# A change to a kernel

A Trainium2 kernel in Tile for eight cores. Each change is traced through the code before it is run; then its result is given, and at the end why.

## The inputs

From the reference program:

~~~python
kernel_name = 'mk_flamingo_gated_d1_seqx_r8_868bf6'
~~~

The reference program's inputs, by name, type and shape, before any split over the cores:

~~~text
x: bfloat16 [4, 256, 256]
ctx_512: bfloat16 [4, 256, 64]
g_xattn: bfloat16 [1]
g_ffn: bfloat16 [1]
L0_xattn_W_k: bfloat16 [64, 64]
L0_xattn_b_k: bfloat16 [64]
L0_xattn_ln_gamma: bfloat16 [256]
L0_xattn_ln_beta: bfloat16 [256]
L0_ffn_router_w: bfloat16 [256, 8]
L0_ffn_w1: bfloat16 [8, 256, 1024]
L0_ffn_w2: bfloat16 [8, 512, 256]
L0_ffn_w_gate: bfloat16 [256, 1024]
L0_ffn_w_up: bfloat16 [256, 1024]
L0_ffn_w_down: bfloat16 [1024, 256]
~~~

## The kernel

This version passes the check below.

~~~python
import struct
import concourse.bass as bass
import concourse.tile as tile
from concourse import mybir
from concourse.libnrt import PhysicalAddress, get_dma_mask_from_physical, logical_to_physical_core_id
BF = mybir.dt.bfloat16
F32 = mybir.dt.float32
I32 = mybir.dt.int32
ACT = mybir.ActivationFunctionType
ALU = mybir.AluOpType
AX = mybir.AxisListType
ENG = mybir.EngineType
C = 96
def input_shard_spec():
    batch = ("core_a", "core_b")
    return {
        "x": (batch, None, None),
        "ctx_512": (batch, None, None),
        "L0_ffn_w1": ("hbm", None, None),
        "L0_ffn_w2": ("hbm", None, None),
        "L0_ffn_w_gate": (None, "hbm"),
        "L0_ffn_w_up": (None, "hbm"),
        "L0_ffn_w_down": ("hbm", None),
    }
def kernel(tc, ins, outs):
    nc = tc.nc
    out = outs[0]
    with (
        tc.sbuf_pool(name="cst", bufs=1) as cst,
        tc.sbuf_pool(name="wk", bufs=2) as wk,
        tc.psum_pool(name="ps", bufs=1) as ps,
        tc.manual_schedule(engines={ENG.Activation, ENG.DVE, ENG.PE, ENG.Pool}),
    ):
        V, S, PE, GP = nc.vector, nc.scalar, nc.tensor, nc.gpsimd
        def sbt(name, shape, dt=F32):
            return cst.tile(shape, dt, name=name)
        def pst(tag, shape, dt=F32, bufs=2):
            return ps.tile(shape, dt, tag=tag, name="p" + tag, bufs=bufs)
        ctx_sb = sbt("ctx_sb", [128, 2, 64], BF)
        x_sb = [sbt(f"x_sb{t}", [128, 256], BF) for t in range(2)]
        wk_sb = sbt("wk_sb", [64, 64], BF)
        gam = sbt("gam", [128, 256], BF)
        bet = sbt("bet", [128, 256], BF)
        rw = sbt("rw", [128, 2, 8], BF)
        gx = sbt("gx", [128, 1], BF)
        gf = sbt("gf", [128, 1], BF)
        wg = sbt("wg", [128, 2, 512], BF)
        wu = sbt("wu", [128, 2, 512], BF)
        wd = sbt("wd", [128, 4, 256], BF)
        w1 = [sbt(f"w1_{e}", [128, 2, 1024], BF) for e in range(4)]
        w2 = [sbt(f"w2_{e}", [128, 4, 256], BF) for e in range(4)]
        nc.sync.dma_start(out=ctx_sb[:], in_=ins["ctx_512"][0].rearrange("(t p) d -> p t d", p=128))
        GP.dma_start(out=wk_sb[:], in_=ins["L0_xattn_W_k"][:, :])
        for t in range(2):
            nc.sync.dma_start(out=x_sb[t][:], in_=ins["x"][0, t * 128:t * 128 + 128, :])
        nc.sync.dma_start(out=gam[:], in_=ins["L0_xattn_ln_gamma"][:].unsqueeze(0).to_broadcast([128, 256]))
        nc.sync.dma_start(out=gx[:], in_=ins["g_xattn"][:].unsqueeze(0).to_broadcast([128, 1]))
        nc.sync.dma_start(out=bet[:], in_=ins["L0_xattn_ln_beta"][:].unsqueeze(0).to_broadcast([128, 256]))
        nc.sync.dma_start(out=gf[:], in_=ins["g_ffn"][:].unsqueeze(0).to_broadcast([128, 1]))
        nc.sync.dma_start(out=wg[:], in_=ins["L0_ffn_w_gate"].rearrange("(k p) f -> p k f", p=128))
        nc.sync.dma_start(out=wu[:], in_=ins["L0_ffn_w_up"].rearrange("(k p) f -> p k f", p=128))
        for e in range(4):
            nc.sync.dma_start(out=w1[e][:], in_=ins["L0_ffn_w1"][e].rearrange("(k p) f -> p k f", p=128))
            nc.sync.dma_start(out=w2[e][:], in_=ins["L0_ffn_w2"][e].rearrange("(k p) f -> p k f", p=128))
            if e == 0:
                nc.sync.dma_start(out=wd[:], in_=ins["L0_ffn_w_down"].rearrange("(k p) f -> p k f", p=128))
        cm = sbt("cm", [128, 128], BF)
        idb = sbt("idb", [128, 128], BF)
        idh = sbt("idh", [128, 128], BF)
        tri = sbt("tri", [128, 128], BF)
        ones = sbt("ones", [128, 512], BF)
        one = ones[:, 0:128]
        iot = sbt("iot", [128, C], BF)
        e5 = sbt("e5", [128, 1])
        V.memset(e5[:], 1e-5)
        S.preload_act_table_set("natural_log_exp_and_others")
        V.memset(idb[:], 0.0)
        V.memset(cm[:], 1.0 / 256)
        GP.affine_select(out=idb[:], in_=idb[:], pattern=[[-1, 128]], base=0, channel_multiplier=1, compare_op=ALU.not_equal, fill=1.0)
        V.memset(ones[:], 1.0)
        V.tensor_scalar(idh[:], idb[:], 0.5, None, ALU.mult)
        par = GP.partition_id() % 2
        GP.dma_start(out=rw[:, :, 0:4], in_=ins["L0_ffn_router_w"][:, bass.ds(par * 4, 4)].rearrange("(k p) e -> p k e", p=128))
        GP.dma_start(out=rw[:, :, 4:8], in_=ins["L0_ffn_router_w"][:, bass.ds(4 - par * 4, 4)].rearrange("(k p) e -> p k e", p=128))
        GP.affine_select(out=tri[:], in_=one, pattern=[[1, 128]], base=0, channel_multiplier=-1, compare_op=ALU.is_gt, fill=0.0)
        GP.iota(iot[:], pattern=[[1, C]], base=0, channel_multiplier=0, allow_small_or_imprecise_dtypes=True)
        def pair(name, w, dt=F32):
            return sbt(name, [128, 2, w], dt)
        s6, mv, cx, nm1, xc = pair("s6", 6), pair("mv", 2), pair("cx", 1), pair("nm1", 1), pair("xc", 256)
        sq, v, lv, q = pair("sq", 256, BF), pair("v", 1), pair("lv", 1), pair("q", 1)
        L, nm, ex, sm = pair("L", 256), pair("nm", 1), pair("ex", 256, BF), pair("sm", 1)
        rs, rt, x1c, lx = pair("rs", 1), pair("rt", 1), pair("x1c", 256, BF), pair("lx", 8)
        hn = [sbt(f"hn{t}", [128, 256], BF) for t in range(2)]
        v2, r2 = pair("v2", 1), pair("r2", 1)
        drt, eT = pair("drt", 128, BF), [sbt(f"eT{t}", [128, 2, 128], BF) for t in range(2)]
        l, m8, mk, mb, pm = pair("l", 8), pair("m8", 8), pair("mk", 4, BF), pair("mb", 4), pair("pm", 4, BF)
        av, dl, th, mh, g2 = pair("av", 1), pair("dl", 4), pair("th", 4), pair("mh", 4), pair("g2", 4, BF)
        hT = sbt("hT", [128, 2, 256], BF)
        xT = sbt("xT", [128, 2, 256], BF)
        cT = sbt("cT", [64, 256], BF)
        cc_sb = sbt("cc_sb", [128, 2, 64], BF)
        G = sbt("G", [64, 64], BF)
        M1 = sbt("M1", [128, 256], BF)
        Mg = sbt("Mg", [128, 256], BF)
        uT = [sbt(f"uT{t}", [128, 128], BF) for t in range(2)]
        cs = sbt("cs", [128, 8])
        eg, eg1, er, tgx, tgf = (sbt(n, [128, 1]) for n in ("eg", "eg1", "er", "tgx", "tgf"))
        cf = sbt("cf", [1, 1])
        part = [sbt(f"part{t}", [128, 256], BF) for t in range(2)]
        every = sbt("every", [128, 4, 512], BF)
        o_sb = [sbt(f"o_sb{t}", [128, 256], BF) for t in range(2)]
        op = [ps.tile([128, 256], F32, name=f"op{t}") for t in range(2)]
        def warm(n, w=512):
            for _ in range(n):
                PE.matmul(dmy[:, 0:w], lhsT=one, rhs=ones[:, 0:w], start=True, stop=True, skip_group_check=True)
        for z in (M1, Mg, *uT):
            V.memset(z[64:128, :], 0.0)
        pmn = pst("u", [128, 65])
        for k in range(2):
            PE.matmul(pmn[:, 0:64], lhsT=cm[:], rhs=ctx_sb[:, k, :], start=(k == 0), stop=(k == 1))
        for k in range(2):
            PE.matmul(pmn[0:64, 64:65], lhsT=ctx_sb[:, k, :], rhs=cm[:, 0:1], start=(k == 0), stop=(k == 1))
        pcT = pst("g", [64, 256], BF)
        for k in range(2):
            PE.transpose(pcT[:, k * 128:k * 128 + 128], ctx_sb[:, k, :], idb[:])
        V.tensor_tensor(cc_sb[:], ctx_sb[:], pmn[:, 0:64].unsqueeze(1).to_broadcast([128, 2, 64]), ALU.subtract)
        V.tensor_scalar(cT[:], pcT[:], pmn[0:64, 64:65], None, ALU.subtract)
        px = [pst("s", [128, 2, 128], BF) for t in range(2)]
        for t in range(2):
            for k in range(2):
                PE.transpose(px[t][:, k, :], x_sb[t][:, k * 128:k * 128 + 128], idb[:])
            S.copy(xT[:, :, t * 128:t * 128 + 128], px[t][:])
            if t == 0:
                pG = pst("g", [64, 64])
                PE.matmul(pG[:], lhsT=wk_sb[:], rhs=wk_sb[:], start=True, stop=True)
                V.tensor_copy(G[:], pG[:])
            V.bn_stats(s6[:, t, :], x_sb[t][:])
        pu = [pst("u", [64, 128]) for t in range(2)]
        pM = pst("g", [64, 256])
        def u_T(t):
            for k in range(2):
                PE.matmul(pu[t][:], lhsT=cc_sb[:, k, :], rhs=xT[:, k, t * 128:t * 128 + 128], start=(k == 0), stop=(k == 1))
            V.tensor_copy(uT[t][0:64, :], pu[t][:])
        PE.matmul(pM[:], lhsT=G[:], rhs=cT[:], start=True, stop=True)
        u_T(0)
        S.copy(M1[0:64, :], pM[:])
        S.activation(eg[:], gx[:], ACT.Exp, scale=2.0)
        sM = [pst("s", [128, 256]) for t in range(2)]
        sG = [pst("g", [128, 256]) for t in range(2)]
        u_T(1)
        for t in range(2):
            V.bn_aggr(mv[:, t, :], s6[:, t, :])
        V.tensor_scalar(cx[:], mv[:, :, 1:2], 1e-5, 256e-6, ALU.add, ALU.mult)
        V.tensor_tensor(Mg[0:64, :], pM[:], gam[0:64, :], ALU.mult)
        for t in range(2):
            PE.matmul(sM[t][:], lhsT=uT[t][:], rhs=M1[:], start=True, stop=True)
        for t in range(2):
            PE.matmul(op[t][:], lhsT=idh[:], rhs=x_sb[t][:], start=True, stop=False, skip_group_check=True)
        for t in range(2):
            PE.matmul(sG[t][:], lhsT=uT[t][:], rhs=Mg[:], start=True, stop=True)
        dmy = pst("u", [128, 512])
        V.tensor_scalar(eg1[:], eg[:], 1.0, None, ALU.add)
        V.reciprocal(er[:], eg1[:])
        V.tensor_scalar(tgx[:], er[:], -2.0, 1.0, ALU.mult, ALU.add)
        V.scalar_tensor_tensor(nm1[:], tgx[:].unsqueeze(1).to_broadcast([128, 2, 1]), -1.0 / 256, mv[:, :, 0:1], ALU.mult, ALU.subtract)
        for t in range(2):
            GP.tensor_scalar(xc[:, t, :], x_sb[t][:], nm1[:, t, :], 1.0, ALU.add, ALU.mult)
        for t in range(2):
            S.activation(sq[:, t, :], sM[t][:], ACT.Square, scale=1.0 / 16, accum_out=v[:, t, :])
            S.activation(lv[:, t, :], v[:, t, :], ACT.Ln, bias=cx[:, t, :])
            S.activation(q[:, t, :], lv[:, t, :], ACT.Exp, scale=-0.5)
        warm(3)
        plg = pst("s", [128, 64])
        plx = pst("u", [128, 24])
        for t in range(2):
            V.scalar_tensor_tensor(L[:, t, :], sG[t][:], q[:, t, :], bet[:], ALU.mult, ALU.add)
            V.tensor_reduce(nm[:, t, :], L[:, t, :], axis=AX.X, op=ALU.max, negate=True)
            S.activation(ex[:, t, :], L[:, t, :], ACT.Exp, bias=nm[:, t, :], accum_out=sm[:, t, :])
        warm(1, 384)
        peT = [pst("g", [128, 2, 128], BF) for t in range(2)]
        for t in range(2):
            for k in range(2):
                PE.transpose(peT[t][:, k, :], ex[:, t, k * 128:k * 128 + 128], idb[:])
            warm(1)
            if t == 0:
                S.copy(eT[0][:], peT[0][:])
                for k in range(2):
                    PE.matmul(plx[:, 0:8], lhsT=one, rhs=rw[:, k, :], start=(k == 0), stop=(k == 1))
                for t_ in range(2):
                    for k in range(2):
                        PE.matmul(plx[:, 8 + 8 * t_:16 + 8 * t_], lhsT=xT[:, k, t_ * 128:t_ * 128 + 128], rhs=rw[:, k, :], start=(k == 0), stop=(k == 1))
        for t in range(2):
            V.reciprocal(rs[:, t, :], sm[:, t, :])
            if t == 1:
                V.tensor_copy(cs[:], plx[:, 0:8])
            V.tensor_tensor(rt[:, t, :], tgx[:], rs[:, t, :], ALU.mult)
            if t == 1:
                V.tensor_copy(eT[1][:], peT[1][:])
            V.scalar_tensor_tensor(x1c[:, t, :], ex[:, t, :], rt[:, t, :], xc[:, t, :], ALU.mult, ALU.add)
            S.activation(sq[:, t, :], x1c[:, t, :], ACT.Square, scale=1.0 / 16, accum_out=v2[:, t, :])
            S.activation(lv[:, t, :], v2[:, t, :], ACT.Ln, bias=e5[:])
            S.activation(r2[:, t, :], lv[:, t, :], ACT.Exp, scale=-0.5)
        def ex_rw(t):
            for k in range(2):
                PE.matmul(plg[:, 24 + 8 * t:32 + 8 * t], lhsT=eT[t][:, k, :], rhs=rw[:, k, :], start=(k == 0), stop=(k == 1))
        ex_rw(0)
        ph = pst("s", [128, 2, 2, 128], BF)
        def h_n(t):
            GP.tensor_scalar(drt[:, t, :], idh[:], 0.0, rt[:, t, :], ALU.add, ALU.mult)
            V.tensor_scalar(hn[t][:], x1c[:, t, :], r2[:, t, :], None, ALU.mult)
        def h_T(t):
            for k in range(2):
                PE.transpose(ph[:, t, k, :], hn[t][:, k * 128:k * 128 + 128], idb[:])
            V.tensor_copy(hT[:, :, t * 128:t * 128 + 128], ph[:, t, :, :])
        def l_x(t):
            V.scalar_tensor_tensor(lx[:, t, :], cs[:], nm1[:, t, :], plx[:, 8 + 8 * t:16 + 8 * t], ALU.mult, ALU.add)
        l_x(0)
        h_n(0)
        l_x(1)
        ex_rw(1)
        warm(3)
        for t in range(2):
            V.scalar_tensor_tensor(l[:, t, :], plg[:, 24 + 8 * t:32 + 8 * t], rt[:, t, :], lx[:, t, :], ALU.mult, ALU.add)
        h_T(0)
        warm(1)
        h_n(1)
        for t in range(2):
            V.max(m8[:, t, :], l[:, t, :])
        V.tensor_tensor(av[:], m8[:, :, 0:1], m8[:, :, 1:2], ALU.add)
        V.tensor_tensor(mk[:], l[:, :, 0:4], m8[:, :, 1:2].to_broadcast([128, 2, 4]), ALU.is_ge)
        V.scalar_tensor_tensor(dl[:], av[:].to_broadcast([128, 2, 4]), -0.5, l[:, :, 0:4], ALU.mult, ALU.add)
        V.tensor_scalar(mb[:], mk[:], -512.0, 512.0, ALU.mult, ALU.add)
        S.preload_act_table_set("silu_and_others")
        sel = [[sbt(f"sel{t}{h}", [128, 2, C], BF) for h in range(2)] for t in range(2)]
        selg = [sbt(f"selg{t}", [128, 4, C], BF) for t in range(2)]
        hs = [sbt(f"hs{h}", [128, 2, 2 * C], BF) for h in range(2)]
        st = [sbt(f"st{t}", [C, 4, 128], BF) for t in range(2)]
        bc = [128, 2, C]
        def select(eng, t, h, io):
            return eng.tensor_tensor(sel[t][h][:], io[:].unsqueeze(1).to_broadcast(bc), pm[:, t, 2 * h:2 * h + 2].unsqueeze(2).to_broadcast(bc), ALU.is_equal)
        def weigh(eng, t, h):
            return eng.tensor_tensor(selg[t][:, 2 * h:2 * h + 2, :], sel[t][h][:], g2[:, t, 2 * h:2 * h + 2].unsqueeze(2).to_broadcast(bc), ALU.mult)
        pgs, pus = [], []
        def shared_up(c, t, half):
            if t == 0 and half == 0:
                pgs.append(pst("g", [128, 2, 256]))
                pus.append(pst("u", [128, 2, 256]))
            pp, w = ((pgs, wg), (pus, wu))[half]
            for f in range(2):
                cc = (c * 2 + f) * 128
                for k in range(2):
                    PE.matmul(pp[c][:, f, t * 128:t * 128 + 128], lhsT=w[:, k, cc:cc + 128], rhs=hT[:, k, t * 128:t * 128 + 128], start=(k == 0), stop=(k == 1))
        def shared_act(c):
            sg = wk.tile([128, 2, 256], BF, name="sg")
            S.activation(sg[:], pgs[c][:], ACT.Silu)
            return sg
        def shared_mul(sg, pu):
            ac = wk.tile([128, 2, 256], BF, name="ac")
            V.scalar_tensor_tensor(ac[:], sg[:], tgf[:], pu[:], ALU.mult, ALU.mult)
            return ac
        def attention(t):
            PE.matmul(op[t][:], lhsT=drt[:, t, :], rhs=ex[:, t, :], start=False, stop=False, skip_group_check=True)
        def shared_down(c, ac, fs_=(0, 1), ts=(0, 1)):
            for f in fs_:
                for t in ts:
                    PE.matmul(op[t][:], lhsT=ac[:, f, t * 128:t * 128 + 128], rhs=wd[:, c * 2 + f, :], start=False, stop=False, skip_group_check=True)
        def expert_up(e, hs):
            pg = pst("g", [128, 4, C])
            pu = pst("u", [128, 4, C])
            for (pp, o) in ((pg, 0), (pu, 512)):
                for f in range(4):
                    for k in range(2):
                        PE.matmul(pp[:, f, :], lhsT=w1[e][:, k, o + f * 128:o + f * 128 + 128], rhs=hs[:, k, e % 2 * C:e % 2 * C + C], start=(k == 0), stop=(k == 1))
            sg = wk.tile([128, 4, C], BF, name="esg")
            S.activation(sg[:], pg[:], ACT.Silu)
            ac = wk.tile([128, 4, C], BF, name="eac")
            V.tensor_tensor(ac[:], sg[:], pu[:], ALU.mult)
            return ac
        def expert_down(e, ac):
            p = pst("s", [C, 256])
            for f in range(4):
                PE.matmul(p[:], lhsT=ac[:, f, :], rhs=w2[e][:, f, :], start=(f == 0), stop=(f == 3))
            y = sbt(f"y{e}", [C, 256], BF)
            (S.copy if e % 2 == 1 else V.tensor_copy)(y[:], p[:])
            return y
        def scatter(e, t):
            PE.matmul(op[t][:], lhsT=st[t][:, e, :], rhs=y[e][:], start=False, stop=(e == 3), skip_group_check=True)
        shared_up(0, 0, 0)
        shared_up(0, 0, 1)
        h_T(1)
        shared_up(1, 0, 0)
        pos = plg[:, 40:48].rearrange("p (t e) -> p t e", t=2)
        cnt = plg[:, 48:52]
        PE.matmul(pos[:, 0, :], lhsT=tri[:], rhs=mk[:, 0, :], start=True, stop=True)
        PE.matmul(pos[:, 1, :], lhsT=one, rhs=mk[:, 0, :], start=True, stop=False)
        PE.matmul(pos[:, 1, :], lhsT=tri[:], rhs=mk[:, 1, :], start=False, stop=True)
        PE.matmul(cnt, lhsT=one, rhs=mk[:, 0, :], start=True, stop=False)
        PE.matmul(cnt, lhsT=one, rhs=mk[:, 1, :], start=False, stop=True)
        V.tensor_tensor(pm[:], mb[:], pos, ALU.add)
        for h in range(2):
            for t in range(2):
                select(V, t, h, iot)
        shared_up(1, 0, 1)
        for half in range(2):
            shared_up(0, 1, half)
        for t in range(2):
            S.activation(th[:, t, :], dl[:, t, :], ACT.Tanh, scale=r2[:, t, :])
        S.activation(tgf[:], gf[:], ACT.Tanh)
        def gather(h):
            p = pst("s", [128, 2, 2 * C])
            for k in range(2):
                for t in range(2):
                    PE.matmul(p[:, k, :], lhsT=hn[t][:, k * 128:k * 128 + 128], rhs=sel[t][h][:].rearrange("p e c -> p (e c)"), start=(t == 0), stop=(t == 1))
            S.copy(hs[h][:], p[:])
        sg0 = shared_act(0)
        shared_up(1, 1, 0)
        gather(0)
        V.tensor_reduce(cf[:], cnt[0:1, :], axis=AX.X, op=ALU.max)
        ac0 = shared_mul(sg0, pus[0])
        V.tensor_scalar(mh[:], mk[:], 0.5, tgf[:], ALU.mult, ALU.mult)
        V.scalar_tensor_tensor(g2[:], th[:], 1.0, mh[:], ALU.add, ALU.mult)
        for h in range(2):
            for t in range(2):
                weigh(GP, t, h)
        with tc.collective(replica_groups=[list(range(8))], shared_outs=[every[:]], shared_ins=[p[:] for p in part], sems=4) as cc:
            shared_up(1, 1, 1)
            sg1 = shared_act(1)
            gather(1)
            most = nc.values_load(cf[:].bitcast(I32), engines=(ENG.PE, ENG.Activation, ENG.DVE), skip_runtime_bounds_check_because="a count of tokens is 0 to 256")
            ac1 = shared_mul(sg1, pus[1])
            a = [None] * 4
            y = [None] * 4
            a[0] = expert_up(0, hs[0])
            shared_down(0, ac0)
            a[1] = expert_up(1, hs[0])
            y[0] = expert_down(0, a[0])
            pst_ = pst("s", [C, 8, 128], BF)
            for t in range(2):
                for e in range(4):
                    PE.transpose(pst_[:, 4 * t + e, :], selg[t][:, e, :], idb[:])
            S.copy(st[0][:], pst_[:, 0:4, :])
            V.tensor_copy(st[1][:], pst_[:, 4:8, :])
            a[2] = expert_up(2, hs[1])
            y[1] = expert_down(1, a[1])
            a[3] = expert_up(3, hs[1])
            y[2] = expert_down(2, a[2])
            scatter(0, 0)
            scatter(1, 0)
            attention(0)
            attention(1)
            y[3] = expert_down(3, a[3])
            shared_down(1, ac1, ts=(0,))
            scatter(2, 0)
            shared_down(1, ac1, (0,), ts=(1,))
            scatter(0, 1)
            scatter(3, 0)
            shared_down(1, ac1, (1,), ts=(1,))
            for e in (1, 2, 3):
                scatter(e, 1)
            fb = tc.alloc_semaphore("overflow")
            fg, fu, fs = pst("g", [128, 512]), pst("u", [128, 512]), pst("s", [128, 512])
            fsb = fs[:].bitcast(BF)
            io, hr = sbt("io", [128, C], BF), sbt("hr", [128, 2, 4 * C], BF)
            fsg, fac, fy = sbt("fsg", [128, 4, C], BF), sbt("fac", [128, 4, C], BF), sbt("fy", [C, 256], BF)
            with tc.If(most > struct.unpack("i", struct.pack("f", C))[0], preferred_fallthrough_block=False):
                finished = {}
                with tc.tile_critical(name="overflow", done=finished):
                    n = 0
                    def step(eng, *fns):
                        nonlocal n
                        eng.wait_ge(fb, n)
                        for f in fns:
                            i = f()
                        i.then_inc(fb, 1)
                        n += 1
                    for r in range(1, -(-256 // C)):
                        step(V, lambda: V.tensor_scalar(io[:], iot[:], float(r * C), None, ALU.add))
                        step(V, *[lambda t=t, h=h: select(V, t, h, io) for t in range(2) for h in range(2)])
                        step(V, *[lambda t=t, h=h: weigh(V, t, h) for t in range(2) for h in range(2)])
                        for k in range(2):
                            step(PE, *[lambda t=t, h=h: PE.matmul(fs[:, h * 2 * C:h * 2 * C + 2 * C], lhsT=hn[t][:, k * 128:k * 128 + 128], rhs=sel[t][h][:].rearrange("p e c -> p (e c)"), start=(t == 0), stop=(t == 1)) for h in range(2) for t in range(2)])
                            step(V, lambda: V.tensor_copy(hr[:, k, :], fs[:, 0:4 * C]))
                        for t in range(2):
                            step(PE, *[lambda e=e: PE.transpose(fsb[0:C, e * 128:e * 128 + 128], selg[t][:, e, :], idb[:]) for e in range(4)])
                            step(V, lambda: V.tensor_copy(st[t][:].rearrange("p e c -> p (e c)"), fsb[0:C, 0:512]))
                        for e in range(4):
                            step(PE, *[lambda pp=pp, o=o, f=f, k=k: PE.matmul(pp[:, f * C:f * C + C], lhsT=w1[e][:, k, o + f * 128:o + f * 128 + 128], rhs=hr[:, k, e * C:e * C + C], start=(k == 0), stop=(k == 1)) for (pp, o) in ((fg, 0), (fu, 512)) for f in range(4) for k in range(2)])
                            step(S, lambda: S.activation(fsg[:].rearrange("p f c -> p (f c)"), fg[:, 0:4 * C], ACT.Silu))
                            step(V, lambda: V.tensor_tensor(fac[:].rearrange("p f c -> p (f c)"), fsg[:].rearrange("p f c -> p (f c)"), fu[:, 0:4 * C], ALU.mult))
                            step(PE, *[lambda f=f: PE.matmul(fs[0:C, 0:256], lhsT=fac[:, f, :], rhs=w2[e][:, f, :], start=(f == 0), stop=(f == 3)) for f in range(4)])
                            step(V, lambda: V.tensor_copy(fy[:], fs[0:C, 0:256]))
                            step(PE, *[lambda t=t: PE.matmul(op[t][:], lhsT=st[t][:, e, :], rhs=fy[:], start=False, stop=False, skip_group_check=True) for t in range(2)])
                    finished[(fb, n)] = [io, hr, fsg, fac, fy, fg, fu, fs, *op, *sel[0], *sel[1], *selg, *st, iot, pm, g2, *hn, idb, *w1, *w2]
            for t in range(2):
                S.copy(part[t][:], op[t][:])
            for arm in tc.SwitchCoreId([ENG.Pool, ENG.DVE, ENG.SP], n=256):
                me = int(arm) % 128
                base = arm.logical - arm.logical % 8
                r = arm.logical % 8
                def core(q):
                    return logical_to_physical_core_id(base + q, arm.node_id_4)
                def pnc(q):
                    return PhysicalAddress.from_phys(core(q), node_id=arm.node_id_4).pnc
                def engines(q, to):
                    return bin(get_dma_mask_from_physical(core(q), core(to))).count("1")
                if r == 0:
                    cc.wait_entry_barrier(synchronizes=[every[:]])
                    for t in range(2):
                        c0, c1 = t * 256, t * 256 + 256
                        cc.wait_inc(cc.sems[t], engines(1, 0), acquire=[every[:, 0, c0:c1]])
                        V.tensor_tensor(o_sb[t][:], part[t][:], every[:, 0, c0:c1], ALU.add)
                        GP.dma_start(out=out[0, t * 128:t * 128 + 128, :], in_=o_sb[t][:])
                    for t in range(2):
                        c0, c1 = t * 256, t * 256 + 256
                        cc.wait_inc(cc.sems[2 + t], sum(engines(q, 0) for q in (2, 4, 6)), acquire=[every[:, 1:4, c0:c1]])
                        nc.sync.dma_start(out=out[1:4, t * 128:t * 128 + 128, :].rearrange("b p d -> p b d"), in_=every[:, 1:4, c0:c1])
                elif r == 1:
                    for t in range(2):
                        cc.remote_dma(every[:, 0, t * 256:t * 256 + 256], part[t][:], remote_sem=cc.sems[t], pid=pnc(0), routing_id=arm.pa.rid,
                                      dma_engine_mask=get_dma_mask_from_physical(me, core(0)))
                elif r % 2:
                    for t in range(2):
                        cc.remote_sem_update(cc.sems[t], pid=pnc(r - 1), routing_id=arm.pa.rid, release_for_reading=[part[t][:]],
                                             dma_engine_mask=get_dma_mask_from_physical(me, core(r - 1)))
                    for t in range(2):
                        cc.wait_inc(cc.sems[2 + t], engines(r - 1, 0), acquire_for_writing=[part[t][:]], block_collective=True)
                else:
                    for t in range(2):
                        cc.wait_inc(cc.sems[t], engines(r + 1, r), acquire=[part[t][:]], block_collective=True)
                        cc.remote_dma_fused([bass.RemoteDMATransfer(
                            srcs=[bass.Src(part[t][:]), bass.Src(part[t][:], pnc=pnc(r + 1), read_sem=cc.sems[2 + t].sem)],
                            dsts=[bass.Dst(every[:, r // 2, t * 256:t * 256 + 256], rid=arm.pa.rid, pnc=pnc(0), write_sem=cc.sems[2 + t].sem)],
                            dma_engine_mask=get_dma_mask_from_physical(me, core(0)), alu_op=bass.HOSTGEN_ALU_ADD)])
~~~

## The check

Each version is built for the chip and then run in the instruction-level simulator with its race detector on. The run must end, and the outputs must be finite and agree with the reference within bounds. A version can fail by a data race, a semaphore race, a deadlock, NaN or inf, wrong values, a read of memory that it has not written, or a refusal by the build. The simulator fills memory that was never written with NaN and refuses most reads of bytes that still belong to an earlier tile. Tile gives a tile its slot at its first write; tiles of one tag take their slots in the order in which the code first writes them, while other ready work may be reordered; a deadlock over slots is found when the kernel is built. The race detector takes semaphore waits and drains, with what follows from them, as order. Queue order serves between TensorE's matmuls and transposes, except in the row-tile case below; on another engine it does not order a compute instruction's write after an earlier compute instruction's read, whatever the distance. It also counts as data races, when nothing orders them, two engines on one PSUM bank and 32-partition quadrant, reads included; two matmuls from different row tiles of one tiling mode into one bank and quadrant; and two Pool instructions in which different Q7 cores both read or both write the same 16 partitions, the cores being counted from each operand's start partition. A wait on an engine's compute instruction covers its earlier compute instructions. Most reads of SBUF or PSUM bytes last written under another tensor's name are refused, padding included.

## Change 1, to the kernel above

~~~diff
--- before.py
+++ after.py
@@ -218,7 +218,10 @@
         h_n(0)
         l_x(1)
         ex_rw(1)
-        warm(3)
+        warm(1)
+        for t in range(2):
+            PE.matmul(op[t][:], lhsT=drt[:, t, :], rhs=ex[:, t, :], start=False, stop=False, skip_group_check=True)
+        warm(1)
         for t in range(2):
             V.scalar_tensor_tensor(l[:, t, :], plg[:, 24 + 8 * t:32 + 8 * t], rt[:, t, :], lx[:, t, :], ALU.mult, ALU.add)
         h_T(0)
@@ -231,6 +234,9 @@
         V.scalar_tensor_tensor(dl[:], av[:].to_broadcast([128, 2, 4]), -0.5, l[:, :, 0:4], ALU.mult, ALU.add)
         V.tensor_scalar(mb[:], mk[:], -512.0, 512.0, ALU.mult, ALU.add)
         S.preload_act_table_set("silu_and_others")
+        S.activation(tgf[:], gf[:], ACT.Tanh)
+        for t in range(2):
+            S.activation(th[:, t, :], dl[:, t, :], ACT.Tanh, scale=r2[:, t, :])
         sel = [[sbt(f"sel{t}{h}", [128, 2, C], BF) for h in range(2)] for t in range(2)]
         selg = [sbt(f"selg{t}", [128, 4, C], BF) for t in range(2)]
         hs = [sbt(f"hs{h}", [128, 2, 2 * C], BF) for h in range(2)]
@@ -258,8 +264,6 @@
             ac = wk.tile([128, 2, 256], BF, name="ac")
             V.scalar_tensor_tensor(ac[:], sg[:], tgf[:], pu[:], ALU.mult, ALU.mult)
             return ac
-        def attention(t):
-            PE.matmul(op[t][:], lhsT=drt[:, t, :], rhs=ex[:, t, :], start=False, stop=False, skip_group_check=True)
         def shared_down(c, ac, fs_=(0, 1), ts=(0, 1)):
             for f in fs_:
                 for t in ts:
@@ -273,7 +277,7 @@
                         PE.matmul(pp[:, f, :], lhsT=w1[e][:, k, o + f * 128:o + f * 128 + 128], rhs=hs[:, k, e % 2 * C:e % 2 * C + C], start=(k == 0), stop=(k == 1))
             sg = wk.tile([128, 4, C], BF, name="esg")
             S.activation(sg[:], pg[:], ACT.Silu)
-            ac = wk.tile([128, 4, C], BF, name="eac")
+            ac = sbt(f"eac{e}", [128, 4, C], BF)
             V.tensor_tensor(ac[:], sg[:], pu[:], ALU.mult)
             return ac
         def expert_down(e, ac):
@@ -297,15 +301,15 @@
         PE.matmul(cnt, lhsT=one, rhs=mk[:, 0, :], start=True, stop=False)
         PE.matmul(cnt, lhsT=one, rhs=mk[:, 1, :], start=False, stop=True)
         V.tensor_tensor(pm[:], mb[:], pos, ALU.add)
-        for h in range(2):
-            for t in range(2):
-                select(V, t, h, iot)
+        for t in range(2):
+            select(V, t, 0, iot)
+        V.tensor_scalar(mh[:], mk[:], 0.5, tgf[:], ALU.mult, ALU.mult)
+        select(V, 0, 1, iot)
+        V.scalar_tensor_tensor(g2[:], th[:], 1.0, mh[:], ALU.add, ALU.mult)
+        select(V, 1, 1, iot)
         shared_up(1, 0, 1)
         for half in range(2):
             shared_up(0, 1, half)
-        for t in range(2):
-            S.activation(th[:, t, :], dl[:, t, :], ACT.Tanh, scale=r2[:, t, :])
-        S.activation(tgf[:], gf[:], ACT.Tanh)
         def gather(h):
             p = pst("s", [128, 2, 2 * C])
             for k in range(2):
@@ -317,8 +321,6 @@
         gather(0)
         V.tensor_reduce(cf[:], cnt[0:1, :], axis=AX.X, op=ALU.max)
         ac0 = shared_mul(sg0, pus[0])
-        V.tensor_scalar(mh[:], mk[:], 0.5, tgf[:], ALU.mult, ALU.mult)
-        V.scalar_tensor_tensor(g2[:], th[:], 1.0, mh[:], ALU.add, ALU.mult)
         for h in range(2):
             for t in range(2):
                 weigh(GP, t, h)
@@ -330,32 +332,26 @@
             ac1 = shared_mul(sg1, pus[1])
             a = [None] * 4
             y = [None] * 4
-            a[0] = expert_up(0, hs[0])
-            shared_down(0, ac0)
-            a[1] = expert_up(1, hs[0])
-            y[0] = expert_down(0, a[0])
+            for e in range(3):
+                a[e] = expert_up(e, hs[e // 2])
             pst_ = pst("s", [C, 8, 128], BF)
             for t in range(2):
                 for e in range(4):
                     PE.transpose(pst_[:, 4 * t + e, :], selg[t][:, e, :], idb[:])
             S.copy(st[0][:], pst_[:, 0:4, :])
             V.tensor_copy(st[1][:], pst_[:, 4:8, :])
-            a[2] = expert_up(2, hs[1])
+            a[3] = expert_up(3, hs[1])
+            y[0] = expert_down(0, a[0])
             y[1] = expert_down(1, a[1])
-            a[3] = expert_up(3, hs[1])
+            shared_down(0, ac0, ts=(1,))
             y[2] = expert_down(2, a[2])
-            scatter(0, 0)
-            scatter(1, 0)
-            attention(0)
-            attention(1)
             y[3] = expert_down(3, a[3])
+            shared_down(0, ac0, ts=(0,))
             shared_down(1, ac1, ts=(0,))
-            scatter(2, 0)
-            shared_down(1, ac1, (0,), ts=(1,))
-            scatter(0, 1)
-            scatter(3, 0)
-            shared_down(1, ac1, (1,), ts=(1,))
-            for e in (1, 2, 3):
+            for e in range(4):
+                scatter(e, 0)
+            shared_down(1, ac1, ts=(1,))
+            for e in range(4):
                 scatter(e, 1)
             fb = tc.alloc_semaphore("overflow")
             fg, fu, fs = pst("g", [128, 512]), pst("u", [128, 512]), pst("s", [128, 512])
~~~

### Trace

1. The diff, hunk by hunk.
 - Hunk 1: `warm(3)` after `ex_rw(1)` becomes `warm(1)`, two attention matmuls into `op[0]` and `op[1]` reading `drt[:, t, :]` and `ex[:, t, :]`, then `warm(1)`.
 - Hunk 2: the `tgf` and `th` tanh activations move up to just after the silu table preload.
 - Hunk 3: `attention(t)` is removed as a function.
 - Hunk 4: `eac` moves from `wk` (bufs=2) to four `cst` tiles `eac0..eac3`, [128, 4, 96] BF.
 - Hunk 5: `mh` and `g2` are interleaved with the four `select` calls on DVE; the old tanh activations are removed.
 - Hunk 6: the old `mh` and `g2` lines are removed.
 - Hunk 7: expert order becomes up 0,1,2, transposes of `selg`, up 3, down 0..3, with shared_down and scatter regrouped; tags `g`, `u`, `s` and banks `op[0]`, `op[1]` are touched.

2. Hunk 1, accumulation state. `op[t]` is opened by `PE.matmul(op[t][:], lhsT=idh[:], rhs=x_sb[t][:], start=True, stop=False, ...)`, which stands earlier in the PE order. Does a `warm` between clear those bits? `warm` writes `dmy`, a tile of tag `u`, while `op[t]` are tiles of their own. The Trainium skill's PSUM page says a first matmul clears bits only in the 2 KiB bank it writes, so `op` keeps its partial sum. The moved matmuls add to the `idh` product.

3. Hunk 1, operand `ex`. `ex[:, t, :]` is written for both t by `S.activation(ex[:, t, :], L[:, t, :], ACT.Exp, ...)`, well before. Those reads have their data.

4. Hunk 1, operand `drt`. Who writes it? Only `GP.tensor_scalar(drt[:, t, :], idh[:], 0.0, rt[:, t, :], ALU.add, ALU.mult)`, inside `h_n(t)`. The code order after the change, by trips:
 - `l_x(0)`
 - `h_n(0)` writes `drt[:, 0, :]`
 - `l_x(1)`, `ex_rw(1)`, `warm(1)`
 - matmul t=0 reads `drt[:, 0, :]`: written.
 - matmul t=1 reads `drt[:, 1, :]`
 - `warm(1)`, the two `l` instructions, `h_T(0)`, `warm(1)`
 - `h_n(1)` writes `drt[:, 1, :]`.
 The t=1 read precedes the only write of its half.

5. Is there another writer of that half? `drt` is made by `pair("drt", 128, BF)`, one [128, 2, 128] tile in `cst` with bufs=1. No memset names it; the loop `for z in (M1, Mg, *uT)` covers other tiles. Elements 128 to 255 of each partition are therefore unwritten when the t=1 matmul runs.

6. Could scheduling put `h_n(1)` first? Tile derives dependencies from the traced order: the later GP write against the earlier PE read is a write after read, so the write waits for the matmul. The listed engines are under `manual_schedule`, PE and Pool included. The order therefore makes the read come first on every schedule, and it is ordered rather than racing. Does the build stop on it? `drt` already has its slot from the `h_n(0)` write, so a tile without a slot is not the case here. Nothing printed shows the builder refusing a half-written tile.

7. What the read returns: `drt` is a named `cst` tile that no earlier tile of that pool shares, so its second half holds the fill for never-written memory, NaN. As lhsT this would make all of `op[1]` NaN, and `part[1]` after it. The first event is the read itself, of 256 bytes per partition on 128 partitions.

8. Hunk 2. `tgf` reads `gf` (DMA) and `th` reads `dl` and `r2`, both written before: `dl` by the line just above the preload, `r2` by the Exp activations. On ACT they follow the preload and precede `shared_act(0)`. No buffer is read early here.

9. Hunks 5 and 6. DVE order becomes `pm`, two selects, `mh`, select, `g2`, select, `cf`, `ac0`. `mh` needs `tgf` and `g2` needs `th`, both written by ACT: `tgf` reads only `gf` (DMA), and `th` depends on earlier DVE work. Does `gather(0)` deadlock? Its `p` of tag `s` takes the slot of `ph`, which ends with the `hT` copy of `h_T(1)`; that copy needs only the `ph` transposes, issued earlier on PE. No cycle forms. `weigh` on GP reads `g2` and `sel` after they are written.

10. Hunk 4. Four tiles of 4*96*2 = 768 bytes replace two slots of 768, so growth is 1536 bytes per partition, small. All four `eac` live at once now; separate names make that possible without a slot cycle. `esg` remains at two slots: `esg` of expert 2 needs expert 0's DVE multiply, which stands ahead in the DVE order.

11. Hunk 7, slots by hand. Tag `g`: `pgs[0]`, `pgs[1]`, then pg0 to pg3; pg2 waits for pg0's Silu on ACT, issued earlier. Tag `u`: `pus[0]`, `pus[1]`, pu0 to pu3; pu0 waits for `ac0`, pu1 for `ac1`, pu2 for `eac0`'s multiply, all ahead in DVE order. Tag `s`: gather 0, gather 1, `pst_`, then four expert_down tiles; `pst_` waits for the `hs[0]` copy, down 0 for the `hs[1]` copy, down 1 for the two `st` copies, down 2 for `y[0]`, down 3 for `y[1]`. Each evacuation stands before the waiting instruction's successors on its own engine, so the chain advances.

12. Hunk 7, sums. For t=0 `shared_down` of 0 and 1 plus `scatter(0..3, 0)`, for t=1 the same: each contribution occurs once, and `attention` occurs once, in hunk 1. `y[e]` and `st[t]` are written before the scatters.

13. Weighing. Slots, space and sums hold in the regrouped expert code. The fault is in hunk 1: the t=1 attention matmul reads `drt[:, 1, :]` before `h_n(1)`, its only writer. It is certain on every schedule. NaN in `op[1]` is its consequence, and the unwritten read is met first. The forecast is a read of memory that was never written.

Verdict before the run: it reads memory that it has not written, or goes out of bounds (chance of passing: 3 in 100).

### Result

The version read memory that it had not written, or went out of bounds.

~~~text
concourse.bass_interp.WorkerFailure: Worker process crashed during simulation: 1 (exit code 1), 2 (exit code 1), 3 (exit code 1), 4 (exit code 1), 5 (exit code 1), 6 (exit code 1), 7 (exit code 1), 8 (exit code 1)
Worker 1 raised RuntimeError: Attempt to read data for sbuf tensor drt_187 (id: 54) accessed memory that's uninitialized
(The other workers' errors are in this exception's `raised`, and on stderr.)
~~~

## Trying a fix

Steps 4 and 5 found it: `drt_187` in the message is the tile `drt`, whose half for t=1 only `h_n(1)` writes. The moved matmul pair needs both halves first. Hoisting both Pool writes keeps the pair early; `rt` is already complete there.

~~~diff
--- before.py
+++ after.py
@@ -206,6 +206,7 @@
         ex_rw(0)
         ph = pst("s", [128, 2, 2, 128], BF)
+        for t in range(2):
+            GP.tensor_scalar(drt[:, t, :], idh[:], 0.0, rt[:, t, :], ALU.add, ALU.mult)
         def h_n(t):
-            GP.tensor_scalar(drt[:, t, :], idh[:], 0.0, rt[:, t, :], ALU.add, ALU.mult)
             V.tensor_scalar(hn[t][:], x1c[:, t, :], r2[:, t, :], None, ALU.mult)
         def h_T(t):
~~~

Both halves of `drt` are now written before the two matmuls in traced order, so each matmul waits for its Pool producer. Those writes need only `idh` and `rt`, issued earlier, so no wait cycle forms. No tile or byte is added. The remaining risk is a fault in the regrouped expert code that the crash hid; the slot chains of tags `g`, `u` and `s` recount as free of cycles. Chance of passing: 92 in 100.

The patched version passed the check.

The run confirms that the unwritten read is gone and that the regrouped expert code passes with it; it was not run on a chip. No run tested the other hunks alone. The patch cures the fault: both Pool writes now precede the pair, which keeps its early place, and no part of the change is given up. Moving only the t = 1 matmul after `h_n(1)` would be another place to mend.

## Why change 1 failed

A wait for a producer arises only if the write is traced before the read; a write traced later waits for the read instead. This comes from Tile building its dependencies in traced order. Before the change, `attention(0)` and `attention(1)` stood long after both `h_n` calls, and that place protected them.

On a chip the result would be wrong: by the code, the matmul would take whatever bytes lay in SBUF as its weights and add the product to `op[1]`, which feeds `part[1]`.

The trace in hindsight. The forecast was right, and by the real cause. Steps 4, 5 and 6 decided it, and they hold.

Step 8 has a false detail: `dl` is not written by the line just above the preload. That line writes `mb`, and `dl` is written one line earlier; it is still written before `th` reads it, so the step's conclusion stands. Step 9 holds when recounted: tag `s` has two slots, and after `plg` comes `ph`, then the `p` of `gather(0)`, which takes `ph`'s slot, whose last reader is the `hT` copy of `h_T(1)`.

The result settles the doubt in step 6 whether the build would stop on a half-written tile: the simulator raised it. Steps 10 to 12 are borne out by the patched version, which keeps those lines.

To carry over. When an instruction that reads a tile, such as a matmul, is moved earlier past a helper that is called once per half, check for each half that the helper's write to that operand is already traced before the new place of the read.
